# A change to a kernel

A Trainium2 kernel in raw Bass. Each change is traced through the code before it is run; then its result is given, and at the end why.

## The reference

~~~python
import numpy as np
import jax
import jax.numpy as jnp
def _softmax(x, axis=-1):
    return jax.nn.softmax(x, axis=axis)
def _gelu(x):
    return jax.nn.gelu(x, approximate=True)
def _silu(x):
    return jax.nn.silu(x)
def _sigmoid(x):
    return jax.nn.sigmoid(x)
def _layernorm(x, axis=-1, eps=1e-5):
    m = jnp.mean(x, axis=axis, keepdims=True)
    v = jnp.var(x, axis=axis, keepdims=True)
    return (x - m) / jnp.sqrt(v + eps)
def _scatter_add(tgt, idx, src, axis=0):
    return tgt.at[idx].add(src)
def _segment_sum(src, seg, n):
    return jax.ops.segment_sum(src, seg, n)
kernel_name = 'mk_adj_resnorm_d1_adj_64_16c427'
def setup_inputs(seed: int = 0):
    np.random.seed(seed)
    _w = jnp.asarray
    def _rec_inputs():
        import jax
        import jax.numpy as jnp
        _gk = jax.random.key(seed)
        x = -9.806e-05 + 1 * jax.random.normal(jax.random.fold_in(_gk, 1), (8192, 64), jnp.float32)
        _a = jax.random.bernoulli(jax.random.fold_in(_gk, 2), 0.00195312, (8192, 8192))
        _a = jnp.logical_or(_a, jnp.swapaxes(_a, -1, -2))
        _a = jnp.logical_or(_a, jnp.eye(8192, dtype=bool))
        _af = _a.astype(jnp.float32)
        adj = _af
        return x, adj
    x, adj = _rec_inputs()
    def _L0_gnn_setup():
        import jax, jax.numpy as jnp
        import numpy as np
        N, D_IN, D_OUT = (8192, 64, 64)
        MAX_NEIGH = 100
        DECAY = 0.5
        key = jax.random.key(seed)
        k1, k2, k3, k4 = jax.random.split(key, 4)
        stdv = 1.0 / np.sqrt(D_OUT)
        inputs = {'input': jax.random.normal(k1, (N, D_IN), dtype=jnp.float32), 'adj': jax.random.randint(k2, (N, N), 0, 2).astype(jnp.float32), 'weight': jax.random.uniform(k3, (D_IN, D_OUT), minval=-stdv, maxval=stdv, dtype=jnp.float32), 'bias': jax.random.uniform(k4, (D_OUT,), minval=-stdv, maxval=stdv, dtype=jnp.float32)}
        return inputs
    _L0_gnn_all = _L0_gnn_setup()
    _L0_gnn_in = {k: v for k, v in _L0_gnn_all.items() if k in ('weight', 'bias', )}
    del _L0_gnn_all
    return {
        "x": x,
        "adj": adj,
        "L0_gnn_weight": _L0_gnn_in["weight"],
        "L0_gnn_bias": _L0_gnn_in["bias"],
    }
def reference(x, adj, L0_gnn_weight, L0_gnn_bias):
    import jax
    import jax.numpy as jnp
    def _L0_gnn_ref(input, adj, weight, bias):
        import jax, jax.numpy as jnp
        import numpy as np
        N, D_IN, D_OUT = (8192, 64, 64)
        MAX_NEIGH = 100
        DECAY = 0.5
        support = input @ weight
        mask = (adj != 0).astype(support.dtype)
        rank = jnp.cumsum(mask, axis=1)
        deg = rank[:, -1:]
        k = jnp.minimum(deg, float(MAX_NEIGH))
        pos = rank - (deg - k)
        w = mask * jnp.where(pos > 0, DECAY ** (k - pos), 0.0)
        out = w @ support + bias
        return out
    x = _layernorm(x + _L0_gnn_ref(x, adj, L0_gnn_weight, L0_gnn_bias), axis=-1)
    return x
_drawn_inputs = setup_inputs
def setup_inputs(seed=0):
    import zlib
    import numpy as np
    out = dict(_drawn_inputs(seed))
    spreads = {}
    factors = {}
    for name, (base, spread) in spreads.items():
        noise = np.random.default_rng([zlib.crc32(name.encode()), seed]).standard_normal(out[name].shape)
        drawn = base * np.exp(spread * noise) if base else spread * noise
        out[name] = jnp.asarray(drawn.astype(out[name].dtype))
    for name, factor in factors.items():
        out[name] = (out[name] * factor).astype(out[name].dtype)
    return out
~~~

## The kernel

This version passes the check below. Parts that the changes do not touch are left out, as marked.

~~~python
def bass_decayed_graph_layernorm(nc, x_columns, adj_blocks, weight, bias, out):
    from contextlib import ExitStack
    from concourse import mybir
    fp32, bf16, fp16 = mybir.dt.float32, mybir.dt.bfloat16, mybir.dt.float16
    u16, i32 = mybir.dt.uint16, mybir.dt.int32
    ALU = mybir.AluOpType
    ACT = mybir.ActivationFunctionType
    AX = mybir.AxisListType
    P = 128
    D, N = x_columns.shape
    GROUPS, BLOCKS, ROWS = adj_blocks.shape[1], adj_blocks.shape[3], adj_blocks.shape[4]
    CHAINS = 2
    CS = range(CHAINS)
    SLABS = N // (ROWS * CHAINS)
    PAIRS = N // P // 2
    STEPS = SLABS * PAIRS
    BANK = 512
    HALVES = ROWS // BANK
    TILES = ROWS // P
    HI, LO, OVER = 0, 1, 2
    UNITS = 4
    MASKS = 7
# ... lines 23 to 30 stand in the diff
    MAX_NEIGH = 100
    OWN = 128
    START = 255
    SPENT = START - MAX_NEIGH
    ABSENT = OWN + SPENT
    ONE = (134 << 7) - 128
    SMALL = 127 - MAX_NEIGH
    TOP = 14
    BIAS, MANTISSA = 127, 23
    EPS = 1e-5
    HALF = N // 2
# ... lines 42 to 49 stand in the diff
        def sb(name, shape, dt):
            return ctx.enter_context(nc.sbuf_tensor(name, shape, dt))
        def pb(name, shape, dt):
            return ctx.enter_context(nc.psum_tensor(name, shape, dt))
        def sem(name):
# ... lines 55 to 75 stand in the diff
        sup_left = sb("sup_left", [P, CHAINS, PARTS, D], fp16)
        left_unscaled = sb("left_unscaled", [P, D], fp32)
        count_hi = sb("count_hi", [P, P], bf16)
# ... lines 79 to 85 stand in the diff
        halves = [sb(f"halves{c}", [P, TILES, 6], fp32) for c in CS]
        moments = [sb(f"moments{c}", [P, TILES, 2], fp32) for c in CS]
# ... lines 88 to 113 stand in the diff
        x_left_made = sem("x_left_made")
        sup_summed = sem("sup_summed")
        left_summed = sem("left_summed")
        step_kept = sem("step_kept")
        left_kept = sem("left_kept")
        scale_steps = sem("scale_steps")
        largest_found = sem("largest_found")
        turned_made = sem("turned_made")
        scales_spread = sem("scales_spread")
        scales_made = sem("scales_made")
# ... lines 124 to 135 stand in the diff
        left_weighed = sem("left_weighed")
        summed = [sem(f"summed{c}") for c in CS]
        sums_copied = [sem(f"sums_copied{c}") for c in CS]
        turns_made = [sem(f"turns_made{c}") for c in CS]
        norm_steps = [sem(f"norm_steps{c}") for c in CS]
        inverted = [sem(f"inverted{c}") for c in CS]
        stored = [sem(f"stored{c}") for c in CS]
        stored_last = [sem(f"stored_last{c}") for c in CS]
        def number(b, i):
            return 2 * i + (b == HI)
        rounds = []
        for i in range(STEPS):
            rounds += [(LO, i), (HI, i)]
            if i > 0 and i % PAIRS == 0:
                rounds.append((OVER, i // PAIRS - 1))
        rounds.append((OVER, SLABS - 1))
        def chains_of(b, i):
            return (1, 0) if b == LO and i > 1 and i % PAIRS == 1 else (0, 1)
        units = [(c, i, TWO) for i in range(0, STEPS - TWO, TWO) for c in CS]
        units += [(c, i, 1) for i in range(STEPS - TWO, STEPS) for c in CS]
        unit_of = {(c, i + k): (u, k) for u, (c, i, pairs) in enumerate(units) for k in range(pairs)}
        masks_made = [(i + k, c) for c, i, pairs in units for k in range(pairs)]
# ... lines 158 to 168 stand in the diff
        def _(sp):
            def load(u):
                c, i, pairs = units[u]
                if u >= UNITS:
                    c_before, i_before, pairs_before = units[u - UNITS]
                    sp.wait_ge(mask_ready[c_before], i_before + pairs_before)
                g, k = divmod(i, TWO)
# ... lines 176 to 198 stand in the diff
                  .then_inc(stored_last[c], 16)
            for c in CS:
                sp.wait_ge(stored[c], (SLABS - 1) * 16)
                sp.wait_ge(stored_last[c], 16)
        @block.gpsimd
        def _(pool):
            def step(made):
                made.then_inc(const_steps, 1)
            step(pool.memset(count_hi[:, :], 0.0))
            step(pool.memset(count_lo[:, :], 0.0))
# ... lines 209 to 234 stand in the diff
                               base=-D, pattern=[[-1, D]], channel_multiplier=1).then_inc(consts_made, 1)
            pool.memset(ones_f[:, :], 1.0).then_inc(consts_made, 1)
# ... lines 237 to 280 stand in the diff
                    .then_inc(inverted[c], 1)
            def store(slab, c):
# ... lines 283 to 301 stand in the diff
                    if slab > 0 and n == NORM_LAST[c]:
                        store(slab - 1, c)
            for c in CS:
# ... lines 305 to 315 stand in the diff
            act.wait_ge(left_summed, 1)
# ... lines 317 to 323 stand in the diff
                act.activation(wts_left[:, :].bitcast(u16), count[0][:, :], ACT.Relu,
                               bias=shift[:, 1:2], scale=float(OWN)).then_inc(left_weighed, 1)
# ... lines 326 to 335 stand in the diff
            for b, i in rounds:
                if b == OVER:
                    weigh_left(i)
                    continue
                for c in chains_of(b, i):
                    weigh(b, i, c)
                if i == 0 and b == HI:
                    act.wait_ge(scales_made, 1)
# ... lines 344 to 352 stand in the diff
            for c in CS:
                copy_sums(SLABS - 1, c)
        @block.vector
        def _(dve):
            def compare(i, c):
                j, (u, k) = i % MASKS, unit_of[c, i]
# ... lines 359 to 373 stand in the diff
                if i % PAIRS == 0:
                    dve.wait_ge(consts_made, CONSTS)
                    dve.tensor_scalar(of, of, start[WINDOW, 0:1], None, ALU.subtract).then_inc(carried[c], 1)
# ... lines 377 to 414 stand in the diff
            def take_scales():
                dve.wait_ge(scales_spread, 1)
                dve.tensor_copy(scales[:, :], spread_scales).then_inc(scales_made, 1)
            def lower(s):
                dve.wait_ge(sup_upper, s + 1)
                dve.scalar_tensor_tensor(out=of_step(s, 1), in0=unscaled(s), scalar=up_scale,
# ... lines 421 to 442 stand in the diff
                for t in range(TILES):
                    now = dve.bn_stats(halves[c][:, t, :], y[c][:, t, :])
                now.then_inc(norm_steps[c], 1)
                dve.wait_ge(norm_steps[c], slab * NORM + STATS)
                for t in range(TILES):
                    now = dve.bn_aggr(moments[c][:, t, :], halves[c][:, t, :])
                now.then_inc(norm_steps[c], 1)
                dve.wait_ge(norm_steps[c], slab * NORM + MOMENTS)
                dve.tensor_scalar(var[c][:, :], moments[c][:, :, 1], EPS, None, ALU.add)\
                   .then_inc(norm_steps[c], 1)
            def norm_last(slab, c):
                dve.wait_ge(norm_steps[c], slab * NORM + VAR)
                dve.tensor_tensor(y[c][:, :, :], y[c][:, :, :],
                                  moments[c][:, :, 0:1].broadcast_to([P, TILES, D]), ALU.subtract)\
                   .then_inc(norm_steps[c], 1)
                dve.wait_ge(norm_steps[c], slab * NORM + CENTRED)
                dve.wait_ge(inverted[c], slab + 1)
# ... lines 460 to 486 stand in the diff
                lower_left(c)
            for i in range(STEPS):
                slab, n = divmod(i, PAIRS)
                wanted = compared_by(min(i + 1, STEPS - 1))
                for c in CS:
                    if i > 1:
# ... lines 493 to 507 stand in the diff
                        norm_first(slab - 1, c)
# ... lines 509 to 517 stand in the diff
                norm_first(SLABS - 1, c)
            for c in CS:
                norm_last(SLABS - 1, c)
        @block.tensor
        def _(pe):
            mm = nc.tensor.matmul
            def halves_of(t):
                return [t[:, h * BANK:(h + 1) * BANK] for h in range(HALVES)]
            def count_pair(b, i, c):
                m = mask[i % MASKS]
                counts = halves_of(count[c])
                if number(b, i) > 0:
                    pe.wait_ge(wts_ready[c], number(b, i))
                if b == LO:
                    if c == 0 and i > 1 and i % PAIRS == 1:
                        pe.wait_ge(left_weighed, i // PAIRS)
                    pe.wait_ge(mask_ready[c], i + 1)
                    for h in range(HALVES):
                        mm(counts[h], count_lo[:, :], m[:, LO, c, h * BANK:(h + 1) * BANK],
                           start=True, stop=False)
                    pe.wait_ge(carried[c], i + 1)
                for h in range(HALVES):
                    now = mm(counts[h], (count_all if b == LO else count_hi)[:, :],
                             m[:, HI, c, h * BANK:(h + 1) * BANK], start=b == HI, stop=True)
# ... lines 542 to 569 stand in the diff
                for h, sums_of in enumerate(halves_of(acc[c])):
# ... lines 571 to 582 stand in the diff
                if b == LO:
                    if n == 0:
                        return [(HI, i - 1)] if i > 0 else []
                    return [] if n == 1 else [(LO, i - 2), (HI, i - 2)] if n == 2 else [(HI, i - 1)]
# ... lines 587 to 607 stand in the diff
                    count_left_over(i)
                    continue
                for c in chains_of(b, i):
                    count_pair(b, i, c)
                    for of in added_after(b, i):
                        add_up(*of, c)
                if (b, i) == (LO, 0):
# ... lines 615 to 631 stand in the diff
    import concourse.bacc as bacc
    import numpy as np
    from concourse import mybir
    from concourse.bass_utils import run_bass_kernel_spmd
    P, GROUP, ROWS = 128, 4, 1024
    x, adj = np.asarray(inputs["x"]), np.asarray(inputs["adj"])
    n = x.shape[0]
    adj_blocks = adj.T.reshape(n // (P * GROUP), GROUP, P, n // ROWS, ROWS)[::-1, ::-1].transpose(3, 0, 2, 1, 4)
    laid_out = {
        "x_columns": x.T,
        "adj_blocks": adj_blocks,
        "weight": np.asarray(inputs["L0_gnn_weight"]),
        "bias": np.asarray(inputs["L0_gnn_bias"]),
# ... lines 645 to 651 left out
    out_shape = (n // ROWS, P, ROWS // P, x.shape[1])
# ... lines 653 to 656 left out
~~~

## The check

Each version is built for the chip and then run in the instruction-level simulator with its race detector on. The run must end, and the outputs must be finite and agree with the reference within bounds. A version can fail by a data race, a semaphore race, a deadlock, NaN or inf, wrong values, a read of memory that it has not written, or a refusal by the build. The simulator fills memory that was never written with NaN and refuses most reads of bytes that still belong to an earlier tile.

## Change 1, to the kernel above

~~~diff
--- before.py
+++ after.py
@@ -23,8 +23,7 @@
     AHEAD = [4, 3, 2, 1]
     TWO = 2
     WINDOW = slice(96, 128)
-    X_LOAD, X_MASK = 20, 28
-    WTS = 6
+    WTS = 3
     TAKE, NORM_FIRST, NORM_LAST = 2, (4, 6), (6, 8)
     PARTS = 2
     assert PARTS * D == P
@@ -42,8 +41,9 @@
     PREP = BANK // D
     PREPS = N // P // PREP
     KEPT = 5
-    CONSTS = 11
-    LEFT = 2 * PAIRS
+    CONSTS = 14
+    LEFT = 2 * PAIRS * CHAINS
+    assert LEFT == P
     ADDED, TURNED, STATS, MOMENTS, VAR, CENTRED, SCALED = range(1, 8)
     NORM = SCALED
     with ExitStack() as ctx:
@@ -55,21 +55,23 @@
             return ctx.enter_context(nc.semaphore(name))
         adj_ring = [sb(f"adj_ring{r}", [P, BLOCKS, ROWS], fp32) for r in range(UNITS)]
         mask = [sb(f"mask{i}", [P, 2, CHAINS, ROWS], bf16) for i in range(MASKS)]
-        left = sb("left", [P, ROWS], bf16)
-        rows = [sb(f"rows{i}", [P, ROWS], bf16) for i in range(2)]
-        wts = [[sb(f"wts{c}_{i}", [P, ROWS], bf16) for i in range(WTS)] for c in CS]
+        mask_rows = [sb(f"mask_rows{i}", [P, ROWS], bf16) for i in range(2)]
+        left_before = [sb(f"left_before{i}", [P, ROWS], bf16) for i in range(2)]
+        wts = [sb(f"wts{i}", [P, 2, CHAINS, ROWS], bf16) for i in range(WTS)]
         wts_left = sb("wts_left", [P, ROWS], bf16)
         x_cols = sb("x_cols", [P, HALF], fp32)
-        x_left = sb("x_left", [P, CHAINS, LEFT], fp32)
-        w_sb = sb("w_sb", [P, D], fp32)
-        largest = sb("largest", [P, PREPS + 1], fp32)
+        x_left = sb("x_left", [P, 2, PAIRS, 2, CHAINS], fp32)
+        w_both = sb("w_both", [P, 2, D], fp32)
+        largest = sb("largest", [P, PREPS], fp32)
         largest_row = sb("largest_row", [P, 1], fp32)
         exponent = sb("exponent", [1, 4], fp32)
-        scales = sb("scales", [P, 3], fp32)
+        scales = sb("scales", [P, 2 + CHAINS], fp32)
         ident = sb("ident", [P, P], fp32)
         both_parts = sb("both_parts", [P, D], fp32)
+        of_half = sb("of_half", [P, CHAINS, D], fp32)
         ones_f = sb("ones_f", [1, P], fp32)
         but_last = sb("but_last", [1, P], fp32)
+        of_chain = sb("of_chain", [1, CHAINS, P], fp32)
         shift = sb("shift", [P, 2], fp32)
         start = sb("start", [P, 1], fp32)
         support = sb("support", [P, PAIRS, 2, PARTS, D], fp16)
@@ -79,7 +81,8 @@
         count_lo = sb("count_lo", [P, P], bf16)
         count_all = sb("count_all", [P, P], bf16)
         count_left = sb("count_left", [P, P], bf16)
-        count_rows = sb("count_rows", [P, P], bf16)
+        count_before = sb("count_before", [P, P], bf16)
+        count_last = [sb(f"count_last{c}", [P, P], bf16) for c in CS]
         bias_sb = sb("bias_sb", [P, 1], fp32)
         sums = [sb(f"sums{c}", [P, ROWS], fp32) for c in CS]
         y = [sb(f"y{c}", [P, TILES, D], fp32) for c in CS]
@@ -88,26 +91,28 @@
         var = [sb(f"var{c}", [P, TILES], fp32) for c in CS]
         inv = [sb(f"inv{c}", [P, TILES], fp32) for c in CS]
         minus_half = sb("minus_half", [P, TILES], fp32)
-        left_adj = sums[1]
         count = [pb(f"count{c}", [P, ROWS], fp32) for c in CS]
         acc = [pb(f"acc{c}", [P, ROWS], fp32) for c in CS]
         prep_bank = [t[:, h * BANK:(h + 1) * BANK] for t in count + acc for h in range(HALVES)]
         kept = [t[:, h * BANK:(h + 1) * BANK] for t in sums for h in range(HALVES)]
         kept.append(y[0][:, :, :].rearrange("p t d -> p (t d)"))
-        left_bank, turned, spread_scales = acc[0][:, 0:D], acc[0][0:1, P:2 * P], acc[0][:, 2 * P:2 * P + 3]
-        prep_steps = [(quarter, b) for first in (0, 1) for b in (LO, HI) for quarter in (first, first + 2)]
+        left_bank, turned = acc[0][:, 0:D], acc[0][0:1, P:2 * P]
+        spread_scales = acc[0][:, 2 * P:2 * P + 2 + CHAINS]
+        prep_steps = [(b, n) for n in range(0, PAIRS // 2, 4) for b in (LO, HI)]
         def of_step(s, part):
-            quarter, b = prep_steps[s]
-            return support[:, quarter * PREP:(quarter + 1) * PREP, b, part, :]
+            b, n = prep_steps[s]
+            return support[:, :, b, part, :].rearrange("p (q n) d -> p q n d", q=2)[:, :, n:n + 4, :]
         def unscaled(s):
-            return (kept[s] if s < KEPT else prep_bank[s]).rearrange("p (t d) -> p t d", d=D)
-        all_scale, up_scale, down_scale = scales[:, 0:1], scales[:, 2:3], scales[:, 1:2]
-        def left_rows(c):
-            return slice(c * LEFT, (c + 1) * LEFT)
+            return (kept[s] if s < KEPT else prep_bank[s]).rearrange("p (n q d) -> p q n d", q=2, d=D)
+        down_scale, up_scale = scales[:, 0:1], scales[:, 1:2]
+        def turned_to(slab, c):
+            return acc[c][:, 0:BANK] if slab < SLABS - 1 else count[1][:, c * BANK:(c + 1) * BANK]
+        def left_scale(c):
+            return scales[:, 2 + c:3 + c]
         const_steps = sem("const_steps")
         consts_made = sem("consts_made")
         tables_made = sem("tables_made")
-        rows_cleared = sem("rows_cleared")
+        w_cleared = sem("w_cleared")
         w_loaded = sem("w_loaded")
         cols_loaded = sem("cols_loaded")
         bias_loaded = sem("bias_loaded")
@@ -124,12 +129,10 @@
         sup_upper = sem("sup_upper")
         sup_lower = sem("sup_lower")
         adj_loaded = [sem(f"adj_loaded{r}") for r in range(UNITS)]
-        left_loaded = sem("left_loaded")
         mask_ready = [sem(f"mask_ready{c}") for c in CS]
-        left_ready = sem("left_ready")
         carried = [sem(f"carried{c}") for c in CS]
-        last_kept = sem("last_kept")
-        row_saved = [sem(f"row_saved{i}") for i in range(MASKS)]
+        mask_rows_saved = [sem(f"mask_rows_saved{i}") for i in range(MASKS)]
+        left_before_saved = [sem(f"left_before_saved{i}") for i in range(WTS)]
         counted = [sem(f"counted{c}") for c in CS]
         wts_ready = [sem(f"wts_ready{c}") for c in CS]
         left_counted = sem("left_counted")
@@ -158,11 +161,8 @@
         def compared_by(i):
             j = min(STEPS, i + AHEAD[min(i // PAIRS, SLABS - 1)]) - 1
             return max(masks_made.index((j, c)) for c in CS) + 1
-        def x_of(slab, c):
-            part, column = divmod((c * SLABS + slab) * ROWS, HALF)
-            return slice(part * D, (part + 1) * D), column
-        def bias_rows(c):
-            return slice((1 - c) * D, (2 - c) * D)
+        def uses(k, i, ring, saved=False):
+            return len([j for j in range(k, i, ring) if not (saved and j % PAIRS == PAIRS - 1)])
         of_groups = adj_blocks.rearrange("s g p b r -> (s g) p b r")
         block = ctx.enter_context(nc.Block())
         @block.sync
@@ -176,23 +176,9 @@
                 sp.dma_start(adj_ring[u % UNITS][:, 0:2 * pairs, :],
                              of_groups[c * SLABS * GROUPS + g, :, 2 * k:2 * (k + pairs), :])\
                   .then_inc(adj_loaded[u % UNITS], 16)
-            def load_left(slab):
-                if slab > 0:
-                    sp.wait_ge(turns_made[1], slab)
-                else:
-                    sp.wait_ge(sup_lower, PREPS)
-                for c in CS:
-                    for k in range(2):
-                        for b, p in ((HI, P - 1), (LO, 0)):
-                            sp.dma_start(left_adj[4 * c + 2 * k + b::8, :],
-                                         adj_blocks[c * SLABS + slab, :, p, 2 * k + b, :])\
-                              .then_inc(left_loaded, 16)
-            sp.dma_start(x_cols[:, :], x_columns.rearrange("d (h n) -> h d n", n=HALF))\
-              .then_inc(cols_loaded, 16)
+            sp.dma_start(x_cols[:, :], x_columns.rearrange("d (h n) -> (d h) n", h=2)).then_inc(cols_loaded, 16)
             for u in range(len(units)):
                 load(u)
-                if u % PAIRS == X_LOAD:
-                    load_left(u // PAIRS)
             for c in CS:
                 sp.wait_ge(norm_steps[c], SLABS * NORM)
                 sp.dma_start(out[c * SLABS + SLABS - 1, :, :, :], y[c][:, :, :])\
@@ -209,26 +195,30 @@
             step(pool.memset(count_all[:, :], -1.0))
             step(pool.memset(ident[:, :], 0.0))
             step(pool.memset(both_parts[:, :], 0.0))
+            step(pool.memset(of_half[:, :, :], 0.0))
             step(pool.memset(but_last[:, :], 1.0))
+            step(pool.memset(of_chain[:, :, :], 0.0))
             step(pool.memset(shift[:, :], -float(OWN * ABSENT)))
             step(pool.memset(start[:, :], 0.0))
-            step(pool.memset(x_left[:, :, :], 0.0))
-            pool.wait_ge(const_steps, 9)
-            for t, later in ((count_hi, 0), (count_lo, 1)):
+            step(pool.memset(x_left[:, :, :, :, :], 0.0))
+            pool.wait_ge(const_steps, 11)
+            for t in (count_hi, count_lo):
                 step(pool.affine_select(out=t[:, :], in_=t[:, :], compare_op=ALU.is_ge, fill=-1.0,
-                                        base=later, pattern=[[1, P]], channel_multiplier=-1))
+                                        base=0, pattern=[[1, P]], channel_multiplier=-1))
             step(pool.affine_select(out=both_parts[:, :], in_=both_parts[:, :], compare_op=ALU.not_equal, fill=1.0,
                                     base=0, pattern=[[-1, D]], channel_multiplier=1))
-            pool.wait_ge(const_steps, 12)
-            for t, later in ((count_hi, 0), (count_lo, 1)):
+            pool.wait_ge(const_steps, 14)
+            for t in (count_hi, count_lo):
                 step(pool.affine_select(out=t[:, :], in_=t[:, :], compare_op=ALU.not_equal,
-                                        fill=float(OWN), base=-later, pattern=[[-1, P]],
-                                        channel_multiplier=1))
-            pool.wait_ge(const_steps, 14)
-            pool.memset(count_hi[:, P - 1:P], 0.0).then_inc(consts_made, 1)
-            pool.memset(count_lo[:, P - 1:P], -1.0 / OWN).then_inc(consts_made, 1)
-            pool.memset(count_all[:, P - 1:P], -1.0 / OWN).then_inc(consts_made, 1)
+                                        fill=float(OWN), base=0, pattern=[[-1, P]], channel_multiplier=1))
+            pool.wait_ge(const_steps, 16)
+            for t in (count_hi, count_lo, count_all):
+                pool.memset(t[:, P - 1:P], -1.0 / OWN).then_inc(consts_made, 1)
             pool.memset(but_last[0:1, P - 1:P], 0.0).then_inc(consts_made, 1)
+            for c in CS:
+                pool.memset(of_chain[0:1, c, c::CHAINS], 1.0).then_inc(consts_made, 1)
+                pool.affine_select(out=of_half[:, c, :], in_=of_half[:, c, :], compare_op=ALU.not_equal, fill=1.0,
+                                   base=-c, pattern=[[-2, D]], channel_multiplier=1).then_inc(consts_made, 1)
             pool.affine_select(out=ident[:, :], in_=ident[:, :], compare_op=ALU.not_equal, fill=1.0,
                                base=0, pattern=[[-1, P]], channel_multiplier=1).then_inc(consts_made, 1)
             pool.affine_select(out=both_parts[:, :], in_=both_parts[:, :], compare_op=ALU.not_equal, fill=1.0,
@@ -237,44 +227,34 @@
             pool.memset(minus_half[:, :], -0.5).then_inc(consts_made, 1)
             pool.affine_select(out=shift[:, 0:1], in_=shift[:, 0:1], compare_op=ALU.not_equal, fill=float(ONE),
                                base=1 - P, pattern=[[0, 1]], channel_multiplier=1).then_inc(consts_made, 1)
+            for c in CS:
+                step(pool.affine_select(out=shift[:, 1:2], in_=shift[:, 1:2], compare_op=ALU.not_equal,
+                                        fill=float(OWN * ((OWN + 1) * START - ABSENT)),
+                                        base=-(4 * (PAIRS - 1) + c), pattern=[[0, 1]], channel_multiplier=1))
+                pool.wait_ge(const_steps, 17 + c)
             pool.affine_select(out=start[:, :], in_=start[:, :], compare_op=ALU.not_equal, fill=float(START),
                                base=1 - P, pattern=[[0, 1]], channel_multiplier=1).then_inc(consts_made, 1)
-            pool.memset(sup_left[:, :, :, :], 0.0).then_inc(consts_made, 1)
-            for t in rows:
-                pool.memset(t[:, :], 0.0).then_inc(rows_cleared, 1)
             pool.wait_ge(consts_made, CONSTS)
             pool.wait_ge(cols_loaded, 16)
-            for c in CS:
-                for h in range(2):
-                    if c + h > 0:
-                        pool.wait_ge(x_left_made, 2 * c + h)
-                    pool.tensor_copy(x_left[h * D:(h + 1) * D, c, h * PAIRS:(h + 1) * PAIRS]
-                                     .rearrange("d (k a) -> d k a", a=2),
-                                     x_cols[h * D:(h + 1) * D, :]
-                                     .rearrange("d (k a) -> d k a", a=2 * P)[:, :, ::2 * P - 1])\
-                        .then_inc(x_left_made, 1)
-            pool.wait_ge(x_left_made, 4)
-            step(pool.memset(count_left[:, :], 0.0))
-            step(pool.memset(count_rows[:, :], 0.0))
-            steps = 16
-            pool.wait_ge(const_steps, steps)
+            for h in range(2):
+                for b in (HI, LO):
+                    column = (1 - b) * P + P - 1
+                    pool.tensor_copy(x_left[:, h, h * PAIRS // 2:(h + 1) * PAIRS // 2, b, :],
+                                     x_cols[:, column::2 * P].rearrange("p (k c) -> p k c", c=1)
+                                     .broadcast_to([P, PAIRS // 2, CHAINS])).then_inc(x_left_made, 1)
+            for t in [count_left, count_before] + count_last:
+                step(pool.memset(t[:, :], 0.0))
+            pool.wait_ge(const_steps, 22)
             def fill(at, value, base, pattern):
-                step(pool.affine_select(out=at, in_=at, compare_op=ALU.not_equal, fill=value,
-                                        base=base, pattern=pattern, channel_multiplier=1))
-            for c in CS:
-                own = count_left[:, left_rows(c)].rearrange("p (k a) -> p k a", a=4)
-                by_pair = count_rows[:, left_rows(c)].rearrange("p (k a) -> p k a", a=2)
-                for at, value, base, pattern in (
-                        (own, OWN + 1.0, 5 - P - 4 * c, [[8, GROUPS], [1, 4]]),
-                        (own[:, 1:GROUPS, 0], 1.0, 8 - P - 4 * c, [[8, GROUPS - 1]]),
-                        (own[:, :, 2], 1.0, 6 - P - 4 * c, [[8, GROUPS]]),
-                        (by_pair[:, :, 1], -1.0, 2 - LEFT - c, [[2, PAIRS]]),
-                        (by_pair[:, 1:PAIRS, 0], -1.0, 2 - LEFT - c, [[2, PAIRS - 1]]),
-                        (by_pair[:, 0:1, 0], 1.0, -(95 + 32 * c), [[0, 1]])):
-                    fill(at, value, base, pattern)
-                    steps += 1
-                    pool.wait_ge(const_steps, steps)
-            pool.memset(minus_half[:, :], -0.5).then_inc(tables_made, 1)
+                return pool.affine_select(out=at, in_=at, compare_op=ALU.not_equal, fill=value,
+                                          base=base, pattern=pattern, channel_multiplier=1)
+            of_pair = count_before.rearrange("p (k b c) -> p k b c", b=2, c=CHAINS)
+            step(fill(of_pair[:, 0:PAIRS - 1, HI, :], OWN + 1.0, -4 - 2 * LO, [[-4, PAIRS - 1], [-1, CHAINS]]))
+            pool.wait_ge(const_steps, 23)
+            fill(of_pair[:, 1:PAIRS, LO, :], 1.0, -4, [[-4, PAIRS - 1], [-1, CHAINS]]).then_inc(tables_made, 1)
+            fill(count_left[:, :], float(OWN), 0, [[-1, P]]).then_inc(tables_made, 1)
+            for c in CS:
+                fill(count_last[c][:, 2 * LO + c:2 * LO + c + 1], 1.0, 1 - P, [[0, 1]]).then_inc(tables_made, 1)
             def invert(slab, c):
                 pool.wait_ge(norm_steps[c], slab * NORM + VAR)
                 pool.tensor_tensor(inv[c][:, :], var[c][:, :], minus_half[:, :], ALU.pow)\
@@ -283,19 +263,28 @@
                 pool.wait_ge(norm_steps[c], slab * NORM + SCALED)
                 pool.dma_start(out[c * SLABS + slab, :, :, :], y[c][:, :, :])\
                     .then_inc(stored[c], 16)
-            def save_row(i):
+            def at_pair(t, n):
+                k = PAIRS - 1 - n
+                return t[4 * k:4 * k + 4, :]
+            def save_mask_rows(i):
                 slab, n = divmod(i, PAIRS)
                 if n == 0 and slab >= 2:
                     pool.wait_ge(left_counted, slab - 1)
-                if i == 0:
-                    pool.wait_ge(rows_cleared, 2)
                 for c in CS:
                     pool.wait_ge(carried[c], i + 1)
-                pool.dma_start(rows[slab % 2][CHAINS * n:CHAINS * (n + 1), :],
-                               mask[i % MASKS][P - 1:P, HI, :, :]).then_inc(row_saved[i % MASKS], 16)
+                pool.dma_start(at_pair(mask_rows[slab % 2], n), mask[i % MASKS][P - 1:P, :, :, :])\
+                    .then_inc(mask_rows_saved[i % MASKS], 16)
+            def save_left_before(i):
+                slab, n = divmod(i, PAIRS)
+                for c in CS:
+                    pool.wait_ge(wts_ready[c], number(HI, i) + 1)
+                pool.dma_start(at_pair(left_before[slab % 2], n), wts[i % WTS][P - 1:P, :, :, :])\
+                    .then_inc(left_before_saved[i % WTS], 16)
             for i in range(STEPS):
                 slab, n = divmod(i, PAIRS)
-                save_row(i)
+                save_mask_rows(i)
+                if n > 0:
+                    save_left_before(i - 1)
                 for c in CS:
                     if slab > 0 and n == NORM_FIRST[c]:
                         invert(slab - 1, c)
@@ -305,11 +294,10 @@
                 invert(SLABS - 1, c)
         @block.scalar
         def _(act):
+            act.wait_ge(w_cleared, 1)
             for h in range(2):
-                act.dma_start(w_sb[h * D:(h + 1) * D, :], weight).then_inc(w_loaded, 16)
-            for h in range(2):
-                act.dma_start(bias_sb[h * D:(h + 1) * D, :], bias.rearrange("(d a) -> d a", a=1))\
-                   .then_inc(bias_loaded, 16)
+                act.dma_start(w_both[h::2, 1 - h, :], weight).then_inc(w_loaded, 16)
+            act.dma_start(bias_sb[D:P, :], bias.rearrange("(d a) -> d a", a=1)).then_inc(bias_loaded, 16)
             for s in range(KEPT):
                 act.wait_ge(sup_summed, s + 1)
                 act.activation(kept[s], prep_bank[s], ACT.Copy).then_inc(step_kept, 1)
@@ -317,7 +305,9 @@
             act.activation(left_unscaled[:, :], left_bank, ACT.Copy).then_inc(left_kept, 1)
             def weigh(b, i, c):
                 act.wait_ge(counted[c], number(b, i) + 1)
-                act.activation(wts[c][number(b, i) % WTS][:, :].bitcast(u16), count[c][:, :], ACT.Relu,
+                if b == LO and i >= WTS and uses(i % WTS, i, WTS, True):
+                    act.wait_ge(left_before_saved[i % WTS], 16 * uses(i % WTS, i, WTS, True))
+                act.activation(wts[i % WTS][:, b, c, :].bitcast(u16), count[c][:, :], ACT.Relu,
                                bias=shift[:, 0:1], scale=float(OWN)).then_inc(wts_ready[c], 1)
             def weigh_left(slab):
                 act.wait_ge(left_counted, slab + 1)
@@ -326,10 +316,9 @@
             def copy_sums(slab, c):
                 act.wait_ge(summed[c], slab + 1)
                 if slab == 0:
-                    act.wait_ge(bias_loaded, 32)
-                of = bias_rows(c)
-                act.activation(sums[c][of, :], acc[c][of, :], ACT.Identity, bias=bias_sb[of, 0:1],
-                               scale=scales[of, 1:2]).then_inc(sums_copied[c], 1)
+                    act.wait_ge(bias_loaded, 16)
+                act.activation(sums[c][D:P, :], acc[c][D:P, :], ACT.Identity, bias=bias_sb[D:P, 0:1],
+                               scale=down_scale[D:P, :]).then_inc(sums_copied[c], 1)
             def make_upper(s):
                 act.activation(of_step(s, 0), unscaled(s), ACT.Copy, scale=up_scale).then_inc(sup_upper, 1)
             act.wait_ge(consts_made, CONSTS)
@@ -344,9 +333,8 @@
                     for s in range(PREPS):
                         make_upper(s)
                     for c in CS:
-                        of = left_rows(c)
-                        act.activation(sup_left[of, c, 0, :], left_unscaled[of, :], ACT.Copy,
-                                       scale=scales[of, 0:1]).then_inc(sup_upper, 1)
+                        act.activation(sup_left[:, c, 0, :], left_unscaled[:, :], ACT.Copy,
+                                       scale=left_scale(c)).then_inc(sup_upper, 1)
                 if b == LO and i > 1 and i % PAIRS == 1:
                     for c in CS:
                         copy_sums(i // PAIRS - 1, c)
@@ -359,15 +347,10 @@
                 if i >= MASKS:
                     for d in CS:
                         dve.wait_ge(counted[d], number(HI, i - MASKS) + 1)
-                    dve.wait_ge(row_saved[j], (i // MASKS) * 16)
+                    dve.wait_ge(mask_rows_saved[j], (i // MASKS) * 16)
                 dve.wait_ge(adj_loaded[u % UNITS], (u // UNITS + 1) * 16)
                 dve.tensor_scalar(mask[j][:, :, c, :], adj_ring[u % UNITS][:, 2 * k:2 * k + 2, :],
                                   0.0, None, ALU.not_equal).then_inc(mask_ready[c], 1)
-            def compare_left(slab):
-                dve.wait_ge(left_loaded, (slab + 1) * 128)
-                if slab > 0:
-                    dve.wait_ge(left_counted, slab)
-                dve.tensor_scalar(left[:, :], left_adj[:, :], 0.0, None, ALU.not_equal).then_inc(left_ready, 1)
             def carry(i, c):
                 of = mask[i % MASKS][WINDOW, HI, c, :]
                 dve.wait_ge(mask_ready[c], i + 1)
@@ -377,38 +360,28 @@
                 else:
                     e = number(LO, i - 1)
                     dve.wait_ge(wts_ready[c], e + 1)
-                    dve.tensor_tensor(of, of, wts[c][e % WTS][WINDOW, :], ALU.subtract).then_inc(carried[c], 1)
-            def keep_last(slab, c):
-                e = number(LO, (slab + 1) * PAIRS - 1)
-                dve.wait_ge(wts_ready[c], e + 1)
-                dve.wait_ge(rows_cleared, 2)
-                dve.tensor_copy(rows[slab % 2][64 + 32 * c:96 + 32 * c, :], wts[c][e % WTS][WINDOW, :])\
-                   .then_inc(last_kept, 1)
+                    dve.tensor_tensor(of, of, wts[(i - 1) % WTS][WINDOW, LO, c, :], ALU.subtract).then_inc(carried[c], 1)
             def find_largest(s):
                 if s < KEPT:
                     dve.wait_ge(step_kept, s + 1)
                 else:
                     dve.wait_ge(sup_summed, s + 1)
-                dve.tensor_reduce(largest[:, s:s + 1], unscaled(s), AX.XY, ALU.max,
-                                  apply_absolute_value=True).then_inc(scale_steps, 1)
-            def find_largest_left():
-                dve.wait_ge(left_kept, 1)
-                dve.tensor_reduce(largest[:, PREPS:PREPS + 1], left_unscaled[:, :], AX.X, ALU.max,
+                dve.tensor_reduce(largest[:, s:s + 1], kept[s] if s < KEPT else prep_bank[s], AX.X, ALU.max,
                                   apply_absolute_value=True).then_inc(scale_steps, 1)
             def find_scales():
-                dve.wait_ge(scale_steps, PREPS + 1)
+                dve.wait_ge(scale_steps, PREPS)
                 dve.tensor_reduce(largest_row[:, :], largest[:, :], AX.X, ALU.max).then_inc(largest_found, 1)
                 dve.wait_ge(turned_made, 1)
                 dve.tensor_reduce(exponent[:, 0:1], turned, AX.X, ALU.max).then_inc(scale_steps, 1)
-                dve.wait_ge(scale_steps, PREPS + 2)
+                dve.wait_ge(scale_steps, PREPS + 1)
                 bits = exponent[:, :].bitcast(i32)
                 dve.tensor_scalar(bits[:, 1:2], bits[:, 0:1], 255 << MANTISSA, None, ALU.bitwise_and)\
                    .then_inc(scale_steps, 1)
-                dve.wait_ge(scale_steps, PREPS + 3)
+                dve.wait_ge(scale_steps, PREPS + 2)
                 least = TOP << MANTISSA
                 dve.tensor_scalar(bits[:, 3:4], bits[:, 1:2], float(least), float((SMALL - TOP) << MANTISSA),
                                   ALU.max, ALU.add).then_inc(scale_steps, 1)
-                dve.wait_ge(scale_steps, PREPS + 4)
+                dve.wait_ge(scale_steps, PREPS + 3)
                 dve.tensor_scalar(bits[:, 2:3], bits[:, 3:4], -1.0,
                                   float((2 * BIAS + SMALL) << MANTISSA), ALU.mult, ALU.add)\
                    .then_inc(scale_steps, 1)
@@ -421,22 +394,19 @@
                                          in1=of_step(s, 0), op0=ALU.mult, op1=ALU.subtract)\
                    .then_inc(sup_lower, 1)
             def lower_left(c):
-                of = left_rows(c)
                 dve.wait_ge(sup_upper, PREPS + 1 + c)
-                dve.scalar_tensor_tensor(out=sup_left[of, c, 1, :], in0=left_unscaled[of, :],
-                                         scalar=scales[of, 0:1], in1=sup_left[of, c, 0, :],
+                dve.scalar_tensor_tensor(out=sup_left[:, c, 1, :], in0=left_unscaled[:, :],
+                                         scalar=left_scale(c), in1=sup_left[:, c, 0, :],
                                          op0=ALU.mult, op1=ALU.subtract).then_inc(sup_lower, 1)
-            def add_x(slab, c):
-                of, column = x_of(slab, c)
+            def copy_sums(slab, c):
                 dve.wait_ge(summed[c], slab + 1)
-                dve.scalar_tensor_tensor(out=sums[c][of, :], in0=acc[c][of, :], scalar=scales[of, 1:2],
-                                         in1=x_cols[of, column:column + ROWS], op0=ALU.mult, op1=ALU.add)\
+                dve.tensor_scalar(sums[c][0:D, :], acc[c][0:D, :], down_scale[0:D, :], None, ALU.mult)\
                    .then_inc(norm_steps[c], 1)
             def take_turned(slab, c):
                 dve.wait_ge(turns_made[c], slab + 1)
                 if slab > 0:
                     dve.wait_ge(stored[c], slab * 16)
-                dve.tensor_copy(y[c][:, :, :], acc[c][:, 0:BANK].rearrange("p (t d) -> p t d", d=D))\
+                dve.tensor_copy(y[c][:, :, :], turned_to(slab, c).rearrange("p (t d) -> p t d", d=D))\
                    .then_inc(norm_steps[c], 1)
             def norm_first(slab, c):
                 dve.wait_ge(norm_steps[c], slab * NORM + TURNED)
@@ -460,27 +430,29 @@
                 dve.tensor_tensor(y[c][:, :, :], y[c][:, :, :],
                                   inv[c][:, :].rearrange("p (t a) -> p t a", a=1).broadcast_to([P, TILES, D]),
                                   ALU.mult).then_inc(norm_steps[c], 1)
+            dve.memset(w_both[:, :, :], 0.0).then_inc(w_cleared, 1)
             done = 0
             def compare_upto(wanted):
                 nonlocal done
                 while done < wanted:
                     compare(*masks_made[done])
                     done += 1
+            for s in range(2):
+                find_largest(s)
             compare_upto(2)
-            for s in range(4):
+            for s in range(2, KEPT):
                 find_largest(s)
             compare_upto(3)
             for c in CS:
                 carry(0, c)
+            find_largest(KEPT)
             compare_upto(4)
-            for s in range(4, PREPS):
+            for s in range(KEPT + 1, PREPS):
                 find_largest(s)
-            find_largest_left()
             find_scales()
             for c in CS:
                 carry(1, c)
             take_scales()
-            compare_upto(6)
             for s in range(PREPS):
                 lower(s)
             for c in CS:
@@ -493,15 +465,10 @@
                         carry(i, c)
                     if c == 0:
                         compare_upto(min(wanted, done + (wanted - done) // 2))
-                if slab > 0 and n == 0:
-                    for c in CS:
-                        keep_last(slab - 1, c)
                 compare_upto(wanted)
-                if n == X_MASK:
-                    compare_left(slab)
                 for c in CS:
                     if slab > 0 and n == 1:
-                        add_x(slab - 1, c)
+                        copy_sums(slab - 1, c)
                     if slab > 0 and n == TAKE:
                         take_turned(slab - 1, c)
                     if slab > 0 and n == NORM_FIRST[c]:
@@ -509,9 +476,7 @@
                     if slab > 0 and n == NORM_LAST[c]:
                         norm_last(slab - 1, c)
             for c in CS:
-                keep_last(SLABS - 1, c)
-            for c in CS:
-                add_x(SLABS - 1, c)
+                copy_sums(SLABS - 1, c)
             for c in CS:
                 take_turned(SLABS - 1, c)
             for c in CS:
@@ -542,28 +507,32 @@
                 now.then_inc(counted[c], 1)
             def count_left_over(slab):
                 pe.wait_ge(wts_ready[0], number(HI, min((slab + 1) * PAIRS, STEPS - 1)) + 1)
-                pe.wait_ge(tables_made, 1)
-                pe.wait_ge(left_ready, slab + 1)
-                pe.wait_ge(last_kept, CHAINS * (slab + 1))
+                pe.wait_ge(tables_made, 2 + CHAINS)
+                last = (slab + 1) * PAIRS - 1
+                pe.wait_ge(wts_ready[1], number(HI, last) + 1)
                 for k in range(MASKS):
-                    pe.wait_ge(row_saved[k], len(range(k, (slab + 1) * PAIRS, MASKS)) * 16)
-                for h, counts in enumerate(halves_of(count[0])):
-                    mm(counts, count_left[:, :], left[:, h * BANK:(h + 1) * BANK], start=True, stop=False)
-                for h, counts in enumerate(halves_of(count[0])):
-                    now = mm(counts, count_rows[:, :], rows[slab % 2][:, h * BANK:(h + 1) * BANK],
-                             start=False, stop=True)
+                    pe.wait_ge(mask_rows_saved[k], uses(k, last + 1, MASKS) * 16)
+                for k in range(WTS):
+                    pe.wait_ge(left_before_saved[k], uses(k, last, WTS, True) * 16)
+                for table, moved in ((count_left, mask_rows[slab % 2]), (count_before, left_before[slab % 2])):
+                    for h, counts in enumerate(halves_of(count[0])):
+                        mm(counts, table[:, :], moved[:, h * BANK:(h + 1) * BANK],
+                           start=table is count_left, stop=False)
+                for c in CS:
+                    for h, counts in enumerate(halves_of(count[0])):
+                        now = mm(counts, count_last[c][:, :], wts[last % WTS][:, HI, c, h * BANK:(h + 1) * BANK],
+                                 start=False, stop=c == CHAINS - 1)
                 now.then_inc(left_counted, 1)
             def add_up(b, i, c):
                 slab, n = divmod(i, PAIRS)
-                e = number(b, i)
                 if i == 0:
                     pe.wait_ge(sup_lower, PREPS + CHAINS)
-                pe.wait_ge(wts_ready[c], e + 1)
+                pe.wait_ge(wts_ready[c], number(b, i) + 1)
                 if b == LO and n == 0 and slab > 0:
                     pe.wait_ge(norm_steps[c], (slab - 1) * NORM + TURNED)
                 for h, sums_of in enumerate(halves_of(acc[c])):
                     mm(sums_of, support[:, n, b, :, :].rearrange("p s d -> p (s d)"),
-                       wts[c][e % WTS][:, h * BANK:(h + 1) * BANK],
+                       wts[i % WTS][:, b, c, h * BANK:(h + 1) * BANK],
                        start=b == LO and n == 0, stop=False, skip_group_check=True)
             def add_up_left(slab, c):
                 pe.wait_ge(left_weighed, slab + 1)
@@ -571,12 +540,19 @@
                     now = mm(sums_of, sup_left[:, c, :, :].rearrange("p s d -> p (s d)"),
                              wts_left[:, h * BANK:(h + 1) * BANK], start=False, stop=True, skip_group_check=True)
                 now.then_inc(summed[c], 1)
+            def turn_x(slab, c):
+                for t in range(TILES):
+                    column = slab * ROWS + t * P
+                    mm(turned_to(slab, c)[:, t * D:(t + 1) * D], x_cols[:, column:column + P], of_half[:, c, :],
+                       start=True, stop=False, skip_group_check=True)
             def turn_sums(slab, c):
                 pe.wait_ge(sums_copied[c], slab + 1)
                 pe.wait_ge(norm_steps[c], slab * NORM + ADDED)
+                if slab < SLABS - 1:
+                    turn_x(slab, c)
                 for t in range(TILES):
-                    now = mm(acc[c][:, t * D:(t + 1) * D], sums[c][:, t * P:(t + 1) * P], both_parts[:, :],
-                             start=True, stop=True)
+                    now = mm(turned_to(slab, c)[:, t * D:(t + 1) * D], sums[c][:, t * P:(t + 1) * P],
+                             both_parts[:, :], start=False, stop=True, skip_group_check=True)
                 now.then_inc(turns_made[c], 1)
             def added_after(b, i):
                 n = i % PAIRS
@@ -587,21 +563,18 @@
                 return [] if n < 2 else [(LO, i - 1), (HI, i - 1), (LO, i)] if n == 2 else [(LO, i)]
             pe.wait_ge(w_loaded, 32)
             pe.wait_ge(cols_loaded, 16)
-            for s in range(0, PREPS, 2):
-                for t in range(PREP):
-                    for now in (s, s + 1):
-                        quarter, b = prep_steps[now]
-                        part, tile = divmod(N // P - 1 - 2 * (quarter * PREP + t) - b, HALF // P)
-                        part = slice(part * D, (part + 1) * D)
-                        column = tile * P + (1 if b == LO else 0)
-                        last = mm(prep_bank[now][:, t * D:(t + 1) * D], x_cols[part, column:column + P],
-                                  w_sb[part, :], start=True, stop=True)
-                        if t == PREP - 1:
-                            last.then_inc(sup_summed, 1)
+            for s, (b, n) in enumerate(prep_steps):
+                for t in range(4):
+                    column = HALF - (2 * (n + t) + b + 1) * P
+                    now = mm(prep_bank[s][:, t * P:(t + 1) * P], x_cols[:, column:column + P],
+                             w_both[:, :, :].rearrange("p q d -> p (q d)"), start=True, stop=True)
+                now.then_inc(sup_summed, 1)
             pe.wait_ge(x_left_made, 4)
             pe.wait_ge(step_kept, KEPT)
-            mm(left_bank, x_left[:, :, :].rearrange("p c k -> p (c k)"), w_sb[:, :], start=True, stop=True)\
-                .then_inc(left_summed, 1)
+            for h in range(2):
+                now = mm(left_bank, x_left[:, h, :, :, :].rearrange("p k b c -> p (k b c)"), w_both[:, 1 - h, :],
+                         start=h == 0, stop=h == 1)
+            now.then_inc(left_summed, 1)
             pe.wait_ge(consts_made, CONSTS)
             for b, i in rounds:
                 if b == OVER:
@@ -615,17 +588,22 @@
                     pe.wait_ge(largest_found, 1)
                     nc.tensor.transpose(turned, largest_row[:, :], ident[:, :]).then_inc(turned_made, 1)
                 if (b, i) == (HI, 0):
-                    pe.wait_ge(scale_steps, PREPS + 5)
-                    mm(spread_scales[:, 0:2], ones_f[:, :], exponent[:, 2:4], start=True, stop=True)
-                    mm(spread_scales[:, 2:3], but_last[:, :], exponent[:, 2:3], start=True, stop=True)\
+                    pe.wait_ge(scale_steps, PREPS + 4)
+                    mm(spread_scales[:, 0:1], ones_f[:, :], exponent[:, 3:4], start=True, stop=True)
+                    for c in CS:
+                        mm(spread_scales[:, 2 + c:3 + c], of_chain[:, c, :], exponent[:, 2:3], start=True, stop=True)
+                    mm(spread_scales[:, 1:2], but_last[:, :], exponent[:, 2:3], start=True, stop=True)\
                         .then_inc(scales_spread, 1)
                 if i > 1 and i % PAIRS == 1:
                     for c in CS:
                         (add_up_left if b == LO else turn_sums)(i // PAIRS - 1, c)
             for c in CS:
                 add_up(HI, STEPS - 1, c)
+            pe.wait_ge(wts_ready[1], number(HI, STEPS - 1) + 1)
+            turn_x(SLABS - 1, 0)
             for c in CS:
                 add_up_left(SLABS - 1, c)
+            turn_x(SLABS - 1, 1)
             for c in CS:
                 turn_sums(SLABS - 1, c)
 def kernel(**inputs):
~~~

### Trace

1. The diff in order, with N=8192, SLABS=4, PAIRS=32, STEPS=128, PREPS=8.
 - Constants: WTS 6 to 3, CONSTS 11 to 14, LEFT 64 to 128.
 - Buffers: `left` and `rows` become `mask_rows` and `left_before` (two each). `wts` holds both blocks and both chains. `x_left`, `w_both`, `of_half`, `of_chain`, `count_before` and `count_last` are new or reshaped.
 - Views: `of_step`, `unscaled`, `turned_to`, `left_scale`.
 - Semaphores: `w_cleared`, `mask_rows_saved`, `left_before_saved` come in; `rows_cleared`, `left_loaded`, `left_ready`, `last_kept`, `row_saved` go.
 - SP: `load_left` is removed and `x_cols` is laid out as (d h).
 - Pool: new tables and the two row-saving DMAs.
 - Act: new `wts` slots, the upper half of the sums only.
 - DVE: `compare_left`, `keep_last` and `add_x` go; `copy_sums` comes.
 - PE: new prep matmuls, `count_left_over`, `turn_x`, accumulating `turn_sums`.

2. Pool counts. The first memsets are count_hi, count_lo, count_all, ident, both_parts, of_half, but_last, of_chain, shift, start, x_left: 11, as `wait_ge(const_steps, 11)` asks. Three selects give 14 and two more give 16. The shift selects give 17 and 18, each awaited. Four table memsets give 22, and one fill gives 23. `consts_made` gets 3 + 1 + 4 (of_chain, of_half) + ident, both_parts, ones_f, minus_half, shift, start = 14. `tables_made` gets 1+1+2 = 4 = 2+CHAINS. All agree. Column 1 of `shift` is finished before `start` makes its increment, so CONSTS covers it.

3. Space, in bytes per partition. adj_ring 65536, mask 57344, mask_rows 4096, left_before 4096, wts 24576, wts_left 2048, x_cols 16384, support 16384, sums 8192, y 4096: 202752. The small tensors are x_left 1024, w_both 512, of_half 512, of_chain 1024, seven count tables 1792, sup_left 512, ident 512, ones_f 512, but_last 512, both_parts 256, left_unscaled 256, halves 384, moments 128, and 244 for the rest: 8180. The total is 210932, below the about 208 KiB that the Trainium skill's SBUF page gives as usable. It fits.

4. Prep layout. Partition 2d+h of `x_cols` holds feature d, node h*4096+n. `w_both[h::2, 1-h, :]` is the weight and the rest is zero by the DVE memset, which the DMA awaits through `w_cleared`. The output slot q=0 is then the second half and q=1 the first. For n=0, t=0, b=HI the column is 3968, so q=0 holds nodes 8064..8191, which is pair 0, and q=1 holds 3968..4095, pair 16. `of_step` has shape [P,2,4,64] with pairs q*16+n, and `unscaled` has the same shape. It matches.

5. Left-over tables. `at_pair` puts pair n at rows 4k..4k+3 with k=31-n, in order (b, c). For HI of pair n the mask row holds m-S, so 128(m-S) needs 129·S from the LO state of pair n-1. That state is at row 4(k+1)+2+c = 4k+6+c, and the fill base -6 with step -4 selects exactly that. For LO the HI state of the same pair is needed, row 4k+c; base -4 for k from 1 agrees. Pair 0 takes START through `shift` at partition 124+c. Pair 31's LO takes its state from `count_last`. The arithmetic is right wherever every operand is finite.

6. Who writes every row of `left_before` before PE reads it? The writer is `save_left_before(i - 1)` under `if n > 0`. For slab 0 the trips are i=1 (pair 0, k=31, rows 124..127), i=16 (pair 15, k=16, rows 64..67) and i=31 (pair 30, k=1, rows 4..7). At i=32, n is 0 and nothing is saved for pair 31. The same holds in every slab, and `uses(..., True)` leaves out `j % PAIRS == PAIRS - 1`, which agrees. Rows 0..3 of both buffers therefore have no writer. The name is new, so any memset of it would be in the diff; the removed `pool.memset(t[:, :], 0.0)` loop cleared the old `rows` buffers, and nothing takes its place.

7. Is that gap read? `count_left_over(0)` issues `mm(counts, table[:, :], moved[:, h * BANK:(h + 1) * BANK]` with `moved = left_before[0]`, on all 128 partitions. The coefficients of `count_before` in rows 0..3 are zero (fills start at rows 6 and 4), but zero times the NaN that fills unwritten memory is NaN. It would reach all of `count[0]`, then `wts_left`. The read happens on every schedule, at the first OVER round, after (HI, 32).

8. Does anything stop the run before that round? Act's LO weighing at i=3 waits `left_before_saved[0]` ≥ 16. That comes from Pool at i=1, which needs `carried[c]` ≥ 2 and `wts_ready` for HI of pair 0. Both precede pair 3, so there is no cycle. At i=34, slot 1, pair 31 is skipped in both the count and the saving, so the values agree. PE's read of `wts[(i-3)%3]` is issued before the count of LO i. The page on TensorE states that matmuls complete in program order, so `counted` orders act's overwrite. At the end of slab 0 the expected saves sum over pairs 0..30, all issued by Pool trip 31. No deadlock is seen.

9. The turned accumulation. `turn_x` writes eight 64-column tiles into one bank, each with `start=True`; `turn_sums` then adds with `start=False`. The Trainium skill's PSUM page says that such a start clears the written-bits of the whole 2 KiB bank in the quadrants touched. After t=7 only columns 448..511 have their bits set. `turn_sums` then overwrites tiles 0..6, so x is lost from seven eighths of the output. This is a second fault, giving finite wrong values, and it is certain in every slab. It comes after slab 0's left-over count, since `turn_sums(0, c)` is issued at i=33.

10. Remaining places. The `x_left` columns 255::256 and 127::256 give 16 values for each h, matching its slices. In the last slab `turn_x(3, 0)` writes `count[1]` only after `wts_ready[1]` reaches its final value, so act has finished reading that bank.

11. Ranking. First met, on every schedule, is PE's read of rows 0..3 of `left_before[0]`, which nothing has written. The cleared written-bits of step 9 would give wrong values later. The unwritten read could also be reported as the NaN it brings, but its nature is an uninitialised read. The forecast is failure by that read.

Verdict before the run: it reads memory that it has not written, or goes out of bounds (chance of passing: 3 in 100).

### Result

The version was refused by the build.

~~~text
AssertionError: scalar_tensor_tensor: in0 lowers to [[1024, 128], [64, 2], [128, 4], [1, 64]], which has 3 free dimensions of more than one element; the compiler back end takes at most two besides the partition dimension (contiguous dimensions merge: slice or rearrange the operand so that they do, or issue one scalar_tensor_tensor per outer index) (the compiler back end: "ScalarTensorTensor instruction requires 2D or 3D inputs")
  line 632, in kernel: bass_decayed_graph_layernorm(nc, *args)
  line 343, in bass_decayed_graph_layernorm: @block.vector
  line 457, in _: lower(s)
  line 393, in lower: dve.scalar_tensor_tensor(out=of_step(s, 1), in0=unscaled(s), scalar=up_scale,
~~~

## Trying a fix

The message refuses in0 of scalar_tensor_tensor in lower(s). The change's unscaled(s) splits a bank as "p (n q d) -> p q n d": q steps 64 for 2, n steps 128 for 4, d steps 1 for 64. Since q is the inner block in memory, nothing merges, and three free dimensions remain where two are allowed. of_step has three too. Fixing q leaves 4 by 64 in all three operands, so lower needs one instruction per q, with the increment on the last. Other scalar_tensor_tensor calls have two dimensions.

Behind the refusal, steps 7 and 9 hold: left_before needs rows 0..3 cleared, and turn_x only one start per bank. Also, removing find_largest_left removed the sole wait on left_kept, leaving the transpose into acc[0] unordered against act's copy of left_bank.

~~~diff
--- before.py
+++ after.py
@@ -42,5 +42,5 @@
     PREPS = N // P // PREP
     KEPT = 5
-    CONSTS = 14
+    CONSTS = 16
     LEFT = 2 * PAIRS * CHAINS
     assert LEFT == P
@@ -226,4 +226,6 @@
             pool.memset(ones_f[:, :], 1.0).then_inc(consts_made, 1)
             pool.memset(minus_half[:, :], -0.5).then_inc(consts_made, 1)
+            for t in left_before:
+                pool.memset(t[0:4, :], 0.0).then_inc(consts_made, 1)
             pool.affine_select(out=shift[:, 0:1], in_=shift[:, 0:1], compare_op=ALU.not_equal, fill=float(ONE),
                                base=1 - P, pattern=[[0, 1]], channel_multiplier=1).then_inc(consts_made, 1)
@@ -370,4 +372,5 @@
                                   apply_absolute_value=True).then_inc(scale_steps, 1)
             def find_scales():
+                dve.wait_ge(left_kept, 1)
                 dve.wait_ge(scale_steps, PREPS)
                 dve.tensor_reduce(largest_row[:, :], largest[:, :], AX.X, ALU.max).then_inc(largest_found, 1)
@@ -391,7 +394,9 @@
             def lower(s):
                 dve.wait_ge(sup_upper, s + 1)
-                dve.scalar_tensor_tensor(out=of_step(s, 1), in0=unscaled(s), scalar=up_scale,
-                                         in1=of_step(s, 0), op0=ALU.mult, op1=ALU.subtract)\
-                   .then_inc(sup_lower, 1)
+                for q in range(2):
+                    now = dve.scalar_tensor_tensor(out=of_step(s, 1)[:, q, :, :], in0=unscaled(s)[:, q, :, :],
+                                                   scalar=up_scale, in1=of_step(s, 0)[:, q, :, :],
+                                                   op0=ALU.mult, op1=ALU.subtract)
+                now.then_inc(sup_lower, 1)
             def lower_left(c):
                 dve.wait_ge(sup_upper, PREPS + 1 + c)
@@ -545,5 +550,5 @@
                     column = slab * ROWS + t * P
                     mm(turned_to(slab, c)[:, t * D:(t + 1) * D], x_cols[:, column:column + P], of_half[:, c, :],
-                       start=True, stop=False, skip_group_check=True)
+                       start=t == 0, stop=False, skip_group_check=True)
             def turn_sums(slab, c):
                 pe.wait_ge(sums_copied[c], slab + 1)
~~~

Each half of lower has two free dimensions, and sup_lower still rises once per s. The two memsets bring consts_made to 16, matching CONSTS, and touch rows that no DMA writes. With only t == 0 starting, the other x tiles overwrite cleared bits and the sums then add. The left_kept wait closes no cycle, since act's copy needs no scales. No space is added. The main risk is the tensor block, which the refused build never reached. Chance of passing: 71 in 100.

The patched version passed the check.

The run confirms that the patched version builds and passes in the simulator; it was not run on a chip. Splitting `lower` by q cures the refusal and keeps the change. No run tested the memsets, `start=t == 0` or the `left_kept` wait alone, so the run alone does not prove any of them needed. Counting the memsets in `consts_made` adds order: every wait for CONSTS includes them. DVE's scale search again waits for act's copy.

## Why change 1 failed

The rule comes from the message: a `scalar_tensor_tensor` operand may keep at most two free dimensions of more than one element after contiguous ones merge. Before the change, `unscaled` used `"p (t d) -> p t d"`, whose dimensions merge into one run, and `of_step` had only t and d. That protected the same call. One instruction for each q covers the same elements within the limit.

On a chip. The build refuses this version, so no program exists and nothing reaches a chip.

The trace in hindsight. Step 4 stopped short, though what it states holds. It found that `unscaled` and `of_step` agree in shape and closed with "It matches". That such operands are legal for `scalar_tensor_tensor` was left unchecked; writing the steps 64, 128 and 1 beside the call in `lower` would have shown dimensions that cannot merge. Step 11 is false in its forecast: it ranked the unwritten read first, but a refused build executes nothing.

The faults of steps 7 and 9 were never run unmended. The patched version clears rows 0..3 of both `left_before` buffers before PE reads them, and `turn_x` clears the bank's bits with its first tile only, so the later adds find them set. The trace also passed over the lost wait on `left_kept` when `find_largest_left` went; the patched version restores it, and no run shows whether the check would have objected.

To carry over. When a change permutes a rearranged view, write out the step and count of each dimension for every instruction that takes it, merge what is contiguous, and compare the result with that instruction's limit; for `scalar_tensor_tensor` the message gives two free dimensions.
